# A change to a kernel

A Trainium2 kernel in raw Bass. Each change is traced through the code before it is run; then its result is given, and at the end why.

## The inputs

From the reference program:

~~~python
kernel_name = 'mk_cond_seq_d4_seqx_r4_11be6b'
~~~

The reference program's inputs, by name, type and shape:

~~~text
x: float32 [16, 256, 288]
cond_1152: float32 [16, 288]
L0_cond_P: float32 [288, 64]
L0_cond_W: float32 [2016, 288]
L0_cond_b: float32 [2016]
L1_cond_W_qkv: float32 [288, 864]
L1_cond_b_qkv: float32 [864]
L1_cond_W_proj: float32 [288, 288]
L1_cond_b_proj: float32 [288]
L1_cond_W_fc1: float32 [288, 1152]
L1_cond_b_fc1: float32 [1152]
L1_cond_W_fc2: float32 [1152, 288]
L1_cond_b_fc2: float32 [288]
L1_cond_W_ada: float32 [288, 1728]
L1_cond_b_ada: float32 [1728]
L2_cond_qkv_w: float32 [288, 864]
L2_cond_qkv_b: float32 [864]
L2_cond_out_w: float32 [288, 288]
L2_cond_out_b: float32 [288]
L2_cond_w1: float32 [288, 1152]
L2_cond_b1: float32 [1152]
L2_cond_w2: float32 [1152, 288]
L2_cond_b2: float32 [288]
L2_cond_ada_w: float32 [288, 1728]
L2_cond_ada_b: float32 [1728]
L3_cond_w_qkv: float32 [288, 864]
L3_cond_b_qkv: float32 [864]
L3_cond_w_proj: float32 [288, 288]
L3_cond_b_proj: float32 [288]
L3_cond_w_fc1: float32 [288, 1152]
L3_cond_b_fc1: float32 [1152]
L3_cond_w_fc2: float32 [1152, 288]
L3_cond_b_fc2: float32 [288]
L3_cond_w_ada: float32 [288, 1728]
L3_cond_b_ada: float32 [1728]
~~~

## The kernel

This version passes the check below. Parts that the changes do not touch are left out, as marked.

~~~python
from contextlib import ExitStack
import concourse.bass as bass
from concourse import mybir
F32 = mybir.dt.float32
F32R = mybir.dt.float32r
ALU = mybir.AluOpType
ACT = mybir.ActivationFunctionType
AX = mybir.AxisListType
P = 128
B, T, C = 16, 256, 288
R = 64
L = 3
# ... lines 13 to 15 left out
FF = 4 * C
# ... lines 17 to 23 left out
GATE_START = 4 * MOD_WIDTH
ADA = GATE_START + 2 * C
NG = H // 4
NF = FF // P
# ... lines 28 to 31 left out
QK_USES, UP_USES = 3, 5
# ... lines 33 to 36 left out
SKEW_COLS = 256
# ... lines 38 to 44 left out
def prepare(nc, dram, keep, early):
    mods, ident = keep["mods"], keep["ident"]
    with ExitStack() as ctx:
# ... lines 48 to 53 left out
        GATE_PART = 2 * C // TILES
# ... lines 55 to 220 left out
        def _(sp):
            sp.dma_start(p_nat[:, :, :], dram["p_nat"]).then_inc(s_p, 16)
            sp.dma_start(cond[:, :, :], dram["cond_t"]).then_inc(s_cond, 16)
            for n in range(4):
                part = slice(n * 1024, (n + 1) * 1024)
                sp.dma_start(w_rot[n][0:KC, :, :], dram["w_rot"][0:KC, :, part]).then_inc(s_wrot[n], 16)
                sp.dma_start(w_rot[n][KC:KC + 1, NCH - 1, :], dram["w_rot"][KC:KC + 1, NCH - 1, part]).then_inc(s_wrot[n], 16)
# ... lines 228 to 247 left out
            for s in range(B):
                if s == 10:
                    sp.wait_ge(s_rows, 2 * L)
                    for k in range(TILES):
                        part = slice(k * GATE_PART, (k + 1) * GATE_PART)
                        sp.dma_start(dram["gate_scratch"][:, :, part].rearrange("l b c -> b l c"),
# ... lines 254 to 283 left out
        def _(act):
# ... lines 285 to 323 left out
            def high_weights(n):
                act.wait_ge(early["s_stage"][n], 16)
                for high, _, full in early["conversion"](n, slice(0, early["pieces"][n]["rows"])):
                    last = A(high, full, ACT.Copy)
                last.then_inc(early["s_v_high"], 2)
            def skew_out(q):
                act.wait_ge(s_skew_ps, q + 1)
                at = q // 2 * SKEW_COLS
                A(v_rot[:, q, :], ada_ps[:, q % 2, at:at + SKEW_COLS], ACT.Copy).then_inc(s_v, 1)
# ... lines 333 to 380 left out
            for k in range(PHASES):
# ... lines 382 to 400 left out
                if k in (6, 7, 8):
                    high_weights(k - 6)
# ... lines 403 to 422 left out
        def _(pe):
# ... lines 424 to 455 left out
            def skew(q):
# ... lines 457 to 461 left out
                at = q // 2 * SKEW_COLS
                for c in range(NCH):
                    k = KC + (c == NCH - 1)
                    for i in range(TILES):
                        last = mm(ada_ps[32 * i:32 * i + B, q % 2, at:at + SKEW_COLS], silu_c[0:k, c, :],
# ... lines 467 to 494 left out
            def high_powers():
                pe.wait_ge(s_power, 2)
                for n in range(NPAIR):
                    at = n % 4 * 2 * R
                    last = halves((ps_a, ps_b)[n // 4][:, at:at + 2 * R], powers[:, n, 1, :],
# ... lines 500 to 502 left out
            def square(f):
# ... lines 504 to 506 left out
                for i, n in enumerate(pairs):
                    for m in range(2):
                        at = (2 * i + m) * R
                        last = halves(bank[:, at:at + R], ef[:, n, 1 - m, :], ef[:, n, m, :])
                last.then_inc(s_square_ps, 1)
            def modulation_rows(l):
# ... lines 513 to 515 left out
                for c in range(NCH):
# ... lines 517 to 520 left out
                    for i in range(TILES):
                        at = GATE_START + i * GATE_PART
                        last = mm(ada_ps[32 * i:32 * i + B, 1, 0:GATE_PART], silu_c[0:k, c, :], w_ada[0:k, l % 2, c, at:at + GATE_PART],
# ... lines 524 to 615 left out
        def _(dve):
# ... lines 617 to 818 left out
            def low_weights(n):
                dve.wait_ge(early["s_v_high"], 2 * n + 2)
                for high, low_part, full in early["conversion"](n, early["pieces"][n]["low_rows"]):
                    last = V.tensor_tensor(low_part, full, high.bitcast(F32), ALU.subtract)
                last.then_inc(early["s_v_low"], 2)
            low_weights(0)
# ... lines 825 to 828 left out
            low_weights(1)
            dve.wait_ge(s_fc_ps, 1)
            V.tensor_copy(f_c[:, :, :].rearrange("p n c -> p (n c)"), ps_a[:, :]).then_inc(s_fc, 1)
            low_weights(2)
# ... lines 833 to 853 left out
            for t in range(2):
                for out, part in ((x_hat[:, t, 0:C], x_in[:, t, :]),
                                  (x_hat[:, t, C:MOD_WIDTH].rearrange("p (n c) -> p n c", n=2),
                                   x_in[:, t, 2 * P:C].unsqueeze(1).to_broadcast([P, 2, C - 2 * P]))):
                    V.tensor_scalar(out, part, mean_var[:, t, 0:1], rstd[:, 1, t:t + 1], ALU.subtract, ALU.mult)\
# ... lines 859 to 861 left out
def layers(nc, dram, keep):
    dram["sum_scratch"] = nc.dram_tensor("sum_scratch", (4, 2 * 512), F32, kind="Internal").ap()
    ident, mods = keep["ident"], keep["mods"]
    with ExitStack() as ctx:
# ... lines 866 to 869 left out
        SLOTS, NP = 3, 9
# ... lines 871 to 884 left out
        s_raw = sem("s_raw")
        s_w_high = sem("s_w_high")
        s_w_low = sem("s_w_low")
# ... lines 888 to 913 left out
        s_v_ps = sem("s_v_ps")
# ... lines 915 to 935 left out
        s_up = sem("s_up")
# ... lines 937 to 941 left out
        s_x_st = sem("s_x_st")
# ... lines 943 to 958 left out
        def staged(n):
            p = pieces[n]
            if n >= NP:
                return up_raw[p["view"]] if p["name"] == "w_up" else down_raw[p["view"]]
            part = staging[0:p["rows"], n % SLOTS, 0:p["cols"]]
            return part.rearrange("p (a c) -> p a c", c=C) if p["name"] in ("w_out", "w_down") else part
# ... lines 965 to 973 left out
        def conversion(n, rows, part=None):
# ... lines 975 to 977 left out
            blocks = slice(0, 6) if part is None else slice(0, 5) if part == "qk" else slice(5, 6)
            return list(zip(qkv_order(p["high"][rows], False), qkv_order(p["low"][rows], False),
                            qkv_order(staged(n)[rows], True)))[blocks]
        def stage(engine, l, n):
            src = dram[pieces[n]["name"]][bass.ds(l, 1)]
            if pieces[n]["name"] == "b_down":
# ... lines 984 to 992 left out
        w_out = [sb(f"w_out{i}", [P, NG, C], F32R) for i in range(2)]
        b_down = sb("b_down", [P, C], F32R)
# ... lines 995 to 1018 left out
            return raw, sb(f"{name}1", shape, F32R)
        w_up = [sb("w_up0", [P, 3, FF], F32R)]
        up_raw, up_low = in_place("w_up", [P, 2, FF])
        w_up.append(up_low)
        w_down = [sb("w_down0", [P, NF, C], F32R)]
        down_raw, down_low = in_place("w_down", [P, NF, C])
        w_down.append(down_low)
        hidden = [sb(f"hidden{i}", [P, NF, T], F32R) for i in range(2)]
        g_full = sb("g_full", [P, 2, 512])
        scores = [ctx.enter_context(nc.psum_tensor(f"scores{i}", [P, 2, 2, T], F32)) for i in range(2)]
        pv_ps = ctx.enter_context(nc.psum_tensor("pv_ps", [P, 512], F32))
        mlp2_ps = ctx.enter_context(nc.psum_tensor("mlp2_ps", [P, 512], F32))
        att_ps = ctx.enter_context(nc.psum_tensor("att_ps", [P, 512], F32))
        mlp_ps = ctx.enter_context(nc.psum_tensor("mlp_ps", [P, 512], F32))
        qk_bank = (att_ps, mlp_ps, att_ps)
        token_bank = (mlp_ps, mlp2_ps)
        up_bank = (mlp_ps, mlp2_ps)
        block = ctx.enter_context(nc.Block())
        PIECES_A, PIECES_B = 16 * 9, 16 * 15
        PRE_EXP, PRE_PV, G_PRE, PRE2, PRE = 2, 2, 2, 2, 1
        TRS = 2
        def qk_rows_of(m):
            return QK_ROWS if m < 2 else 3 * PAIR
        pieces += [groups("w_out", w_out, n, 2) for n in range(2)]
        pieces += [chunks("w_up", w_up, 2, slice(n * 384, n * 384 + 384)) for n in range(3)]
        bias_rows = b_down[0:R // 2 + 1, :]
        pieces += [piece("b_down", bias_rows, bias_rows, slice(R // 2, R // 2 + 1), None, R // 2 + 1, C)]
        assert len(pieces) == NP
        pieces += [chunks("w_up", w_up, c, slice(0, FF)) for c in range(2)]
# ... lines 1048 to 1061 stand in the diff
            prologue()
            half_step(0, 0)
            with engine.Fori(0, L - 1) as l:
                half_step(l, 1)
                with engine.Fori(2, B - 2) as b:
                    half_step(l, b)
                half_step(l, B - 2)
                half_step(l, B - 1)
                half_step(l + 1, 0)
            half_step(L - 1, 1)
            with engine.Fori(2, B - 2) as b:
                half_step(L - 1, b)
            half_step(L - 1, B - 2)
            half_step(L - 1, B - 1)
            epilogue()
        def neighbours(l, b):
            start = isinstance(l, int) and isinstance(b, int) and l == 0 and b == 0
            final = isinstance(l, int) and isinstance(b, int) and l == L - 1
            return not start, not (final and b >= B - 1), not (final and b >= B - 2)
        def at(b, n):
            return isinstance(b, int) and b == n
        @block.sync
        def _(sp):
            def hold(semaphore, value):
                sp.wait_ge(semaphore, value)
                sp.sem_inc(s_tick[0], 1)
            sp.sem_inc(s_stack_a, 16)
            sp.sem_inc(s_stack_b, 16)
            sp.sem_inc(s_xin, 16)
            sp.wait_ge(s_out_st, 16 * B)
            sp.sem_inc(s_x_st, 16 * B)
            gate_rows = dram["gate_scratch"].rearrange("l b c -> (l b) c")
            def load_x_in(it, b):
                hold(s_xhat_a, 4 * it)
                hold(s_x_st, 16 * it + 16)
                sp.dma_start(x_in[:, :, :], dram["out"][b]).then_inc(s_xin, 16)
            def into_stack(j, part, src, rows, units, signal):
                sp.dma_start(q_stack[PAIR * j:PAIR * j + PAIR, units, :].bitcast(F32),
                             qk[part][rows, src, :].bitcast(F32)).then_inc(signal, 16)
            def head_into_stack(j, par, part, src, row, units, signal, key=True):
                dest = slice(PAIR * j + HD * par, PAIR * j + HD * par + HD)
                stack = k_stack[dest, units, par, :] if key else q_stack[dest, units, :]
                sp.dma_start(stack.bitcast(F32), qk[part][row:row + HD, src, :].bitcast(F32)).then_inc(signal, 16)
# ... lines 1105 to 1123 left out
                hold(s_neg, it + 1 + PRE)
                sp.dma_start(q_stack[PAIR_ROWS:PAIR_ROWS + 1, :, :].bitcast(F32),
                             neg_max[0:H // 2, :].bitcast(F32)).then_inc(s_neg_st, 16)
            def raw_weights(name, tile, l, free, count, order):
                hold(free, count)
                hold(s_raw, 32 * l + 16 * order)
                sp.dma_start(tile, dram[name][bass.ds(l, 1)].rearrange("l p a c -> (l p) a c")[:, 0:tile.shape[1], :])\
                  .then_inc(s_raw, 16)
            def store(it, b):
                hold(s_x_out, 2 * it + 2 + PRE2)
                sp.dma_start(dram["out"][b], x_out[:, :, :]).then_inc(s_x_st, 16)
            def gate(it, tile, which, signal, free, count):
                hold(free, count)
                row = gate_rows[bass.ds(it, 1), which * C:(which + 1) * C]
                sp.dma_start(tile[:, :], row.rearrange("a c -> (a c)").partition_broadcast(P)).then_inc(signal, 16)
            def prologue():
                load_x_in(1, 1)
                sp.wait_ge(s_kinit, 6)
                stacks(0, first=True)
                negated_maxima(0)
            def half_step(l, b):
                it = l * B + b
                before, after, after_next = neighbours(l, b)
                if at(b, 1):
                    raw_weights("w_down", down_raw[:, :, :], l, s_down, 2 * (it - 1) + PRE, 1)
                hold(s_x_one, 2 * it + PRE)
                sp.dma_start(x_mid[:, :, :], dram["out"][b]).then_inc(s_xmid, 16)
                gate(it, gate_a, 0, s_gate_a, s_proj_gated, 2 * it + PRE)
                if after_next:
# ... lines 1153 to 1160 stand in the diff
                if before:
                    store(it - 1, (b - 1) % B if isinstance(b, int) else b - 1)
            def epilogue():
                store(L * B - 1, B - 1)
            whole_run(sp, prologue, half_step, epilogue)
            sp.wait_ge(s_x_st, 16 * B * (L + 1))
        @block.gpsimd
        def _(pool):
            tt = nc.gpsimd.tensor_tensor
            for sm in (s_x_one, s_o_lo, s_hlo_m):
                pool.sem_inc(sm, PRE)
            pool.sem_inc(s_x_out, PRE2)
            pool.sem_inc(s_g_lo, G_PRE)
            def inverse_deviation(order, it):
                pool.wait_ge(s_var[order], 2 * it + 2)
                pool.sem_inc(s_tick[1], 1)
                nc.gpsimd.tensor_scalar(rstd[:, 0, :], mean_var[:, :, 1], EPS, None, ALU.add).then_inc(s_pow[order], 1)
                pool.wait_ge(s_pow[order], it + 1)
                tt(rstd[:, 1, :], rstd[:, 0, :], minus_half[:, :], ALU.pow).then_inc(s_rstd[order], 1)
            def low(out, full, high, signal):
                tt(out, full, high.bitcast(F32), ALU.subtract).then_inc(signal, 1)
            def low_weights(name, l, which=None, last_layer=False):
                for n in OF[name] if which is None else [OF[name][k] for k in which]:
                    p = pieces[n]
                    rows = p["low_rows"]
                    pool.wait_ge(s_w_high, converted(n, l))
                    for high, low_part, full in conversion(n, rows):
                        last = tt(low_part, full, high.bitcast(F32), ALU.subtract)
                    last.then_inc(s_w_low, 1)
                    follower = (l, n + SLOTS) if n + SLOTS < NP else (l + 1, n % SLOTS)
                    pool.wait_ge(s_w_low, converted(n, l))
                    if n >= NP:
                        continue
                    if n + SLOTS < NP or not last_layer:
                        stage(pool, *follower)
            def stage_behind(l, which, part, last_layer=False):
                for n in which:
                    pool.wait_ge(s_v_low, converted_by_vector(n, part, l))
                    if n + SLOTS < NP:
                        stage(pool, l, n + SLOTS)
                    elif not last_layer:
                        stage(pool, l + 1, n % SLOTS)
            def attention_low(it):
                pool.wait_ge(s_h_a, NCH * it + NCH)
                pool.wait_ge(s_hhi_a, NCH * it + NCH)
                low(h_att[1][:, :, :], h_full[:, 0:2, :], h_att[0][:, 0:2, :], s_hlo_a)
                rows = slice(C - 2 * P, 2 * (C - 2 * P))
                pool.wait_ge(s_hlo_a, it + 1)
                low(h_att[0][rows, 2, :], h_full[rows, 2, :], h_att[0][rows, 2, :], s_hst_a)
                pool.wait_ge(s_hst_a, it + 1)
            def prologue():
                stage_behind(0, OF["w_in"], "v")
                attention_low(0)
                inverse_deviation(0, 1)
                low_weights("w_out", 0)
                attention_low(1)
            def half_step(l, b):
                it = l * B + b
                before, after, after_next = neighbours(l, b)
                if before:
                    add_attention(it - 1)
# ... lines 1222 to 1229 stand in the diff
                    inverse_deviation(0, it + 2)
                if at(b, 0) and before:
                    low_weights("w_out", l)
                if before:
                    for n in range(UP_USES):
                        hidden_low(it - 1, n)
                if at(b, 1):
                    stage_behind(l, OF["b_down"], "down", last_layer)
                if at(b, B - 1) and after:
                    stage_behind(l + 1, OF["w_in"], "v")
                for half in range(2):
                    pool.wait_ge(s_o, 2 * it + half + 1)
                    tt(o_full[:, half, :], o_full[:, half, :], inv_sum[:, half, :], ALU.mult).then_inc(s_o_norm, 1)
                for half in range(2):
                    pool.wait_ge(s_o_norm, 2 * it + half + 1)
                    low(o_att[1][:, half, :], o_full[:, half, :], o_att[0][:, half, :], s_o_lo)
                if before:
                    add_mlp(it - 1, 0)
                if after_next:
                    attention_low(it + 2)
                if before:
                    add_mlp(it - 1, 1)
                if at(b, 0):
                    low_weights("w_up_raw", l, (0,))
            def add_attention(it):
                pool.wait_ge(s_xmid, 16 * it + 16)
                for t in range(2):
                    pool.wait_ge(s_proj_gated, 2 * it + t + 1 + PRE)
                    tt(x_one[:, t, :], x_mid[:, t, :], gated[:, t, :], ALU.add).then_inc(s_x_one, 1)
# ... lines 1259 to 1261 left out
            def hidden_low(it, n):
                tiles = slice(2 * n, min(2 * n + 2, NF))
                width = (tiles.stop - tiles.start) * T
                pool.wait_ge(s_gelu, 2 * (UP_USES * it + n + 1))
                low(hidden[1][:, tiles, :].rearrange("p a t -> p (a t)"), g_full[:, n % 2, 0:width],
                    hidden[0][:, tiles, :].rearrange("p a t -> p (a t)"), s_g_lo)
            def add_mlp(it, t):
                pool.wait_ge(s_down_gated, 2 * it + t + 1 + PRE2)
                if t == 0:
                    pool.wait_ge(s_x_st, 16 * it + 16 * B)
                tt(x_out[:, t, :], x_one[:, t, :], gated[:, t, :], ALU.add).then_inc(s_x_out, 1)
            def epilogue():
                it = L * B - 1
                add_attention(it)
                inverse_deviation(1, it)
                mlp_low(it)
                for n in range(UP_USES):
                    hidden_low(it, n)
                for t in range(2):
                    add_mlp(it, t)
            whole_run(pool, prologue, half_step, epilogue)
        @block.scalar
        def _(act):
            act.sem_inc(s_exp, PRE_EXP)
            act.sem_inc(s_neg, PRE)
            act.sem_inc(s_neg_st, 16)
            act.sem_inc(s_v, PRE)
            act.sem_inc(s_o_full, PRE)
            evict = nc.scalar.activation
            def high_weights(name, l, which=None):
                for n in OF[name] if which is None else [OF[name][k] for k in which]:
                    if n < NP:
                        act.wait_ge(s_stage[n % SLOTS], 16 * (l * (NP // SLOTS) + n // SLOTS + 1))
                    else:
                        act.wait_ge(s_raw, 32 * l + 16)
# ... lines 1297 to 1302 stand in the diff
                        act.wait_ge(s_hlo_a, a_before)
                        act.wait_ge(s_hst_a, a_before)
                    if m_before is not None:
                        act.wait_ge(s_hlo_m, m_before + PRE)
                        act.wait_ge(s_hhi_m, 3 * m_before)
                act.wait_ge(s_v_ps, 2 * it + PRE)
                for c in chunks:
                    act.wait_ge(s_tr_a, TRS * it + c // 2 + 1)
                    rows = P if c < 2 else KC
                    bank = att_ps if c < 2 else pv_ps
                    for tile, done in ((h_full, s_h_a), (h_att[0], s_hhi_a)):
                        evict(tile[0:rows, c, :], bank[0:rows, (c % 2) * T:(c % 2 + 1) * T], ACT.Identity,
                              scale=mods[0:rows, 2, c, bass.ds(it, 1)], bias=mods[0:rows, 0, c, bass.ds(it, 1)])\
                            .then_inc(done, 1)
            def qk_high(it, n):
                act.wait_ge(s_qk_ps, QK_USES * it + n + 1)
                if n == 0:
                    act.wait_ge(s_stack_a, PIECES_A * it + 16)
                    act.wait_ge(s_stack_b, PIECES_B * it + 16)
                tiles = slice(2 * n, min(2 * n + 2, QK_TILES))
                rows = qk_rows_of(2 * n)
                width = (tiles.stop - tiles.start) * T
                evict(qk[0][0:rows, tiles, :].rearrange("p a t -> p (a t)"), qk_bank[n][0:rows, 0:width], ACT.Copy)\
                    .then_inc(s_qk_hi, 1)
            def v_evict(it, kt):
                act.wait_ge(s_v_ps, 2 * it + kt + 1 + PRE)
                if kt == 0:
                    act.wait_ge(s_pv, NG * it + PRE_PV)
                evict(v_sb[:, kt, :, 0:HD], att_ps[:, 0:C].rearrange("p (h d) -> p h d", d=HD), ACT.Copy)\
# ... lines 1332 to 1359 left out
                act.wait_ge(s_inv, it + 1)
                act.dma_start(dram["inv_scratch"].rearrange("i (j e) -> (i j) e", e=32), inv_few[:, :])\
                  .then_inc(s_inv_st, 16)
            def spread_inverse(it, parts):
                act.wait_ge(s_inv_st, 16 * it + 16)
                for i in parts:
                    act.dma_start(inv_sum[32 * i:32 * i + 32, :, :].rearrange("d h t -> d (h t)"),
                                  dram["inv_scratch"][i].partition_broadcast(32)).then_inc(s_inv_ld, 16)
            def gelu(it, n):
                act.wait_ge(s_up, UP_USES * it + n + 1 + PRE)
                act.wait_ge(s_g_lo, UP_USES * it + max(n - 1, 0) + G_PRE)
                if n == 0:
                    act.wait_ge(s_down, 2 * it + PRE)
                tiles = slice(2 * n, min(2 * n + 2, NF))
                width = (tiles.stop - tiles.start) * T
                bank = up_bank[n % 2]
                evict(g_full[:, n % 2, 0:width], bank[:, 0:width], ACT.Gelu_apprx_tanh).then_inc(s_gelu, 1)
                evict(hidden[0][:, tiles, :].rearrange("p a t -> p (a t)"), bank[:, 0:width], ACT.Gelu_apprx_tanh)\
                    .then_inc(s_gelu, 1)
            def prologue():
                act.wait_ge(s_init, 5)
                attention_modulate(0, (0, 1, 2), None, None)
                for n in range(QK_USES):
                    qk_high(0, n)
                for kt in range(2):
                    v_evict(0, kt)
                attention_modulate(1, (0, 1, 2), 1, None)
                high_weights("w_out", 0)
            def half_step(l, b):
# ... lines 1389 to 1397 stand in the diff
                    if n < 2:
                        exponentials(it, n)
                for u in range(2, 5):
                    exponentials(it, u)
                    if at(b, 0) and before and u == 3:
                        act.wait_ge(s_proj, 2 * it + PRE)
                        high_weights("w_out", l)
                exponentials(it, 5)
                copy_o(it, 0)
                exponentials(it, 6)
                exponentials(it, 7)
                if before:
                    load_table(ACT.Gelu_apprx_tanh)
                copy_o(it, 1)
                if after:
                    v_evict(it + 1, 0)
                gather_sums(it)
                if before:
                    gelu(it - 1, 0)
                load_sums(it)
                if before:
                    gelu(it - 1, 1)
                if after:
                    v_evict(it + 1, 1)
                if before:
                    for n in range(2, UP_USES):
                        gelu(it - 1, n)
                        if n == 2:
                            store_inverse(it)
                        if n == 3:
                            spread_inverse(it, (0, 1))
                    spread_inverse(it, (2, 3))
                    load_table(ACT.Exp)
                else:
                    store_inverse(it)
                    spread_inverse(it, range(4))
                if after_next:
                    attention_modulate(it + 2, (0, 1, 2), None if before else it + 2, it if before else None)
                if at(b, 0):
                    high_weights("w_up_raw", l, (0,))
            def epilogue():
                it = L * B - 1
                for n in range(UP_USES):
                    gelu(it, n)
            whole_run(act, prologue, half_step, epilogue)
        @block.tensor
        def _(pe):
            mm = nc.tensor.matmul
            pe.sem_inc(s_st, PRE)
            pe.sem_inc(s_down, PRE)
            pe.sem_inc(s_pv, PRE_PV)
            for sm in (s_v_ps, s_up, s_max_ps, s_proj):
                pe.sem_inc(sm, PRE)
            pe.sem_inc(s_tr_m, PRE)
            def split(out, high, low_part, weights, steps, start=True, stop=True):
                n, total = 0, 3 * len(steps)
                for s in steps:
                    a, c = s
                    for left, w in ((high, 0), (high, 1), (low_part, 0)):
                        last = mm(out, a(left), c(weights[w]), start=start and n == 0, stop=stop and n == total - 1)
                        n += 1
                return last
            def channel_steps(w, h):
                for c in range(2):
                    for i, j in ((0, 0), (0, 1), (1, 0)):
                        yield w[i][:, c, :], h[j][:, c, :]
                yield w[0][0:STACK, 2, :], h[0][0:STACK, 2, :]
            def transposes(it, bank, chunks, done):
# ... lines 1466 to 1506 left out
            def values(it, kt):
# ... lines 1508 to 1514 left out
                last.then_inc(s_v_ps, 1)
# ... lines 1516 to 1529 left out
            def maxima_transposes(it, after):
                pe.wait_ge(s_max, 8 * it + 8)
                pe.wait_ge(s_hhi_a, NCH * (it + 2 if after else it + 1))
# ... lines 1533 to 1559 left out
            def projection(it, t):
# ... lines 1561 to 1563 left out
                split(token_bank[t][:, 0:C], o_att[0], o_att[1], w_out,
                      [(lambda o, g=g: o[:, g // 2, (g % 2) * T + t * P:(g % 2) * T + (t + 1) * P],
                        lambda w, g=g: w[:, g, :]) for g in range(NG)]).then_inc(s_proj, 1)
            def up(it, n):
# ... lines 1568 to 1573 left out
                else:
                    pe.wait_ge(s_gelu, 2 * (UP_USES * it + n - 1))
                for m in range(2 * n, min(2 * n + 2, NF)):
                    for count, (w, h) in enumerate(channel_steps(w_up, h_mlp)):
                        last = mm(up_bank[n % 2][:, (m % 2) * T:(m % 2 + 1) * T], w[:, m * P:(m + 1) * P], h,
                                  start=count == 0, stop=count == 6)
                last.then_inc(s_up, 1)
            def down(it, t, part):
                if part == 0:
                    if t == 0:
                        pe.wait_ge(s_gelu, 2 * (UP_USES * it + UP_USES))
                    mm(token_bank[t][:, 0:C], ones[:, :], b_down[:, :], start=True, stop=False)
                tiles = range(3 * part, 3 * part + 3)
                pe.wait_ge(s_g_lo, UP_USES * it + tiles[-1] // 2 + 1 + G_PRE)
                last = split(token_bank[t][:, 0:C], hidden[0], hidden[1], w_down,
                             [(lambda h, m=m: h[:, m, t * P:(t + 1) * P], lambda w, m=m: w[:, m, :]) for m in tiles],
                             start=False, stop=part == 2)
                if part == 2:
                    last.then_inc(s_down, 1)
            def weights_ready(name, l, part=None):
                n = OF[name].stop - 1
                if part is None:
                    pe.wait_ge(s_w_low, converted(n, l))
                else:
                    pe.wait_ge(s_v_low, converted_by_vector(n, part, l))
            def prologue():
                attention_transposes(0, v_before=False)
                pe.wait_ge(s_init, 5)
                weights_ready("w_in", 0, "v")
# ... lines 1603 to 1609 left out
            def half_step(l, b):
                it = l * B + b
                before, after, after_next = neighbours(l, b)
                if before:
                    if at(b, 1):
                        weights_ready("w_out", l)
                    projection(it - 1, 0)
                maxima_transposes(it, after)
                if before:
                    projection(it - 1, 1)
                if after and at(b, B - 1):
                    weights_ready("w_in", l + 1, "qk")
                for n in range(3):
                    if after:
                        qk_tiles(it + 1, n, m_between=before)
                    shifted_unit(it, n)
                shifted_unit(it, 3)
                if before:
                    mlp_transposes(it - 1, after)
                shifted_unit(it, 4)
                weighted_values(it, 0)
                weighted_values(it, 1)
                shifted_unit(it, 5)
                shifted_unit(it, 6)
                if after and at(b, B - 1):
                    weights_ready("w_in", l + 1, "v")
                if after:
                    values(it + 1, 0)
                shifted_unit(it, 7)
# ... lines 1639 to 1645 stand in the diff
                if before:
                    up(m, 1)
                if after:
                    values(it + 1, 1)
                if before:
                    for n in range(2, UP_USES):
                        if after and n == UP_USES - 1:
                            score_unit(it + 1, 0)
                        up(m, n)
                elif after:
                    score_unit(it + 1, 0)
                if after:
                    score_unit(it + 1, 1)
                if after_next:
                    attention_transposes(it + 2)
                if at(b, 1):
                    weights_ready("b_down", l, "down")
                for n in range(6):
                    if before:
                        down(m, n // 3, n % 3)
                    if after and n < 5:
                        score_unit(it + 1, n + 2)
                    if after and n == 4:
                        score_unit(it + 1, 7)
            def epilogue():
                it = L * B - 1
                projection(it, 0)
                projection(it, 1)
                mlp_transposes(it, False)
                for n in range(UP_USES):
                    up(it, n)
                for t in range(2):
                    for part in range(3):
                        down(it, t, part)
            whole_run(pe, prologue, half_step, epilogue)
        @block.vector
        def _(dve):
# ... lines 1683 to 1686 left out
            nc.vector.memset(b_down[:, :].bitcast(F32), 0.0).then_inc(s_init, 1)
# ... lines 1688 to 1698 left out
            def x_hats(order, it, x_tile, done):
                dve.wait_ge(s_var[order], 2 * it + 2)
                dve.wait_ge(s_rstd[order], it + 1)
                for t in range(2):
                    for out, part in ((x_hat[:, t, 0:C], x_tile[:, t, :]),
                                      (x_hat[:, t, C:MOD_WIDTH].rearrange("p (n c) -> p n c", n=2),
                                       x_tile[:, t, 2 * P:C].unsqueeze(1).to_broadcast([P, 2, C - 2 * P]))):
                        nc.vector.tensor_scalar(out, part, mean_var[:, t, 0:1], rstd[:, 1, t:t + 1],
                                                ALU.subtract, ALU.mult).then_inc(done, 1)
            def attention_norm(it):
                def ready(t):
                    if t == 0:
                        dve.wait_ge(s_xin, 16 * it + 16)
                norm(0, it, x_in, ready, s_xhat_a)
            def high(h, it, done):
                low_rows = slice(C - 2 * P, 2 * (C - 2 * P))
                nc.vector.tensor_copy(h[0:KC, 2, :], h_full[0:KC, 2, :]).then_inc(done, 1)
                nc.vector.tensor_copy(h[:, 0:2, :], h_full[:, 0:2, :]).then_inc(done, 1)
                dve.wait_ge(done, 3 * it + 1)
                tt(h[low_rows, 2, :], h_full[low_rows, 2, :], h[low_rows, 2, :].bitcast(F32), ALU.subtract)\
                    .then_inc(done, 1)
            def qk_low(it, n):
                dve.wait_ge(s_qk_hi, QK_USES * it + n + 1)
                tiles = slice(2 * n, min(2 * n + 2, QK_TILES))
                rows = qk_rows_of(2 * n)
                width = (tiles.stop - tiles.start) * T
                tt(qk[1][0:rows, tiles, :].rearrange("p a t -> p (a t)"), qk_bank[n][0:rows, 0:width],
                   qk[0][0:rows, tiles, :].rearrange("p a t -> p (a t)").bitcast(F32), ALU.subtract)\
                    .then_inc(s_qk_lo, 1)
            def convert_weights(l, which, part):
                for n in which:
# ... lines 1730 to 1736 stand in the diff
                for n in which:
                    dve.wait_ge(s_v_high, converted_by_vector(n, part, l))
                    for high, low_part, full in conversion(n, pieces[n]["low_rows"], part):
                        last = tt(low_part, full, high.bitcast(F32), ALU.subtract)
                    last.then_inc(s_v_low, 1)
            def unit_max(it, u):
                dve.wait_ge(s_score, 8 * it + u + 1)
                if u == 0:
                    dve.wait_ge(s_max_ps, it + PRE)
                nc.vector.tensor_reduce(out=maxima[:, :, :, u], in_=scores[u % 2][:, :, :, :],
                                        axis=AX.X, op=ALU.max).then_inc(s_max, 1)
            def inverse(it):
                dve.wait_ge(s_sum, 16 * it + 16)
                nc.vector.reciprocal(inv_few[:, :], sums[:, :]).then_inc(s_inv, 1)
            def normalise(it):
                dve.wait_ge(s_inv_ld, 64 * it + 64)
                dve.wait_ge(s_proj, 2 * it + PRE)
                for half in range(2):
                    tt(o_att[0][:, half, :], o_full[:, half, :], inv_sum[:, half, :], ALU.mult).then_inc(s_o, 1)
            def gate_projection(it):
                dve.wait_ge(s_gate_a, 16 * it + 16)
                for t in range(2):
                    dve.wait_ge(s_proj, 2 * it + t + 1 + PRE)
                    dve.wait_ge(s_x_out, 2 * it - 1 + t + PRE2)
                    tt(gated[:, t, :], token_bank[t][:, 0:C], gate_a[:, :], ALU.mult).then_inc(s_proj_gated, 1)
            def mlp_norm(it):
                norm(1, it, x_one, lambda t: dve.wait_ge(s_x_one, 2 * it + t + 1 + PRE), s_xhat_m)
            def mlp_modulate(it, h_before):
                dve.wait_ge(s_hlo_a, h_before)
                for c in range(NCH):
# ... lines 1767 to 1770 left out
                    nc.vector.tensor_scalar(h_full[0:rows, c, :], bank[0:rows, (c % 2) * T:(c % 2 + 1) * T],
                                            mods[0:rows, 3, c, bass.ds(it, 1)], mods[0:rows, 1, c, bass.ds(it, 1)],
                                            ALU.mult, ALU.add).then_inc(s_h_m, 1)
            def mlp_high(it):
                dve.wait_ge(s_h_m, NCH * it + NCH)
                dve.wait_ge(s_up, UP_USES * it + PRE)
# ... lines 1777 to 1786 left out
                dve.wait_ge(s_tr_a, TRS)
                x_hats(0, 1, x_in, s_xhat_a)
                for u in range(8):
                    unit_max(0, u)
            def half_step(l, b):
                it = l * B + b
                before, after, after_next = neighbours(l, b)
                if before:
                    gate_projection(it - 1)
                    mlp_norm(it - 1)
                if after:
                    qk_low(it + 1, 0)
                if before:
                    dve.wait_ge(s_tr_a, TRS * (it + 2 if after else it + 1))
                    x_hats(1, it - 1, x_one, s_xhat_m)
                if after:
                    qk_low(it + 1, 1)
                    qk_low(it + 1, 2)
                if before:
                    mlp_modulate(it - 1, it + 2 if after else it + 1)
                    mlp_high(it - 1)
                if after_next:
                    attention_norm(it + 2)
                if after_next:
                    dve.wait_ge(s_tr_a, TRS * (it + 2))
                    dve.wait_ge(s_tr_m, TRS * it + PRE)
                    x_hats(0, it + 2, x_in, s_xhat_a)
                if at(b, 1):
                    convert_weights(l, OF["w_down"], "down")
# ... lines 1816 to 1825 stand in the diff
                    if u == 3:
                        normalise(it)
                    if u == 5 and before:
                        gate_down(it - 1, 0)
                    if after:
# ... lines 1831 to 1836 stand in the diff
                mlp_norm(it)
                dve.wait_ge(s_tr_a, TRS * (it + 1))
                x_hats(1, it, x_one, s_xhat_m)
                mlp_modulate(it, it + 1)
                mlp_high(it)
                gate_down(it, 0)
                gate_down(it, 1)
            whole_run(dve, prologue, half_step, epilogue)
def _in_chunks(np, weight, bias):
    n = weight.shape[1]
    out = np.zeros((KC + 1, NCH, n), weight.dtype)
    out[0:KC] = weight.reshape(NCH, KC, n).transpose(1, 0, 2)
    out[KC, NCH - 1] = bias
    return out
def _stacked(np, weight, bias):
    tail = weight[2 * P:]
    out = np.zeros((P, 3, weight.shape[1]), weight.dtype)
    out[:, 0], out[:, 1] = weight[0:P], weight[P:2 * P]
    out[0:STACK, 2] = np.concatenate([tail, tail, tail, bias[None], bias[None]])
    return out
def _modulation(np, weight, bias):
    columns = []
    for k in MOD_KINDS:
        columns += list(range(k * C, k * C + 2 * P)) + 3 * list(range(k * C + 2 * P, (k + 1) * C))
    columns += list(range(2 * C, 3 * C)) + list(range(5 * C, 6 * C))
    return _in_chunks(np, weight[:, columns], bias[columns])
def _by_head(np, weight, bias):
    out = np.zeros((P, NG, C), weight.dtype)
    for g in range(NG):
# ... lines 1866 to 1869 left out
_LAYERS = [
    dict(qkv=("L1_cond_W_qkv", "L1_cond_b_qkv"), out=("L1_cond_W_proj", "L1_cond_b_proj"),
         up=("L1_cond_W_fc1", "L1_cond_b_fc1"), down=("L1_cond_W_fc2", "L1_cond_b_fc2"),
         ada=("L1_cond_W_ada", "L1_cond_b_ada")),
    dict(qkv=("L2_cond_qkv_w", "L2_cond_qkv_b"), out=("L2_cond_out_w", "L2_cond_out_b"),
         up=("L2_cond_w1", "L2_cond_b1"), down=("L2_cond_w2", "L2_cond_b2"),
         ada=("L2_cond_ada_w", "L2_cond_ada_b")),
    dict(qkv=("L3_cond_w_qkv", "L3_cond_b_qkv"), out=("L3_cond_w_proj", "L3_cond_b_proj"),
         up=("L3_cond_w_fc1", "L3_cond_b_fc1"), down=("L3_cond_w_fc2", "L3_cond_b_fc2"),
         ada=("L3_cond_w_ada", "L3_cond_b_ada")),
]
def _layout(np, inputs):
# ... lines 1882 to 1888 left out
    b_down = np.zeros((L, R // 2 + 1, C), f)
    for n, w in enumerate(_LAYERS):
        b_down[n, [0, R // 2]] = a[w["down"][1]]
    pick = lambda key, lay: np.stack([lay(np, a[w[key][0]], a[w[key][1]]) for w in _LAYERS])
    return {
# ... lines 1894 to 1900 left out
        "w_out": pick("out", _by_head),
        "w_up": pick("up", _stacked),
        "w_down": np.stack([a[w["down"][0]].reshape(NF, P, C).transpose(1, 0, 2) for w in _LAYERS]),
        "b_down": b_down,
# ... lines 1905 to 1929 left out
    arrays, dram = {}, {}
    for name, a in _layout(_np, inputs).items():
        arrays[f"in_{name}"] = _np.ascontiguousarray(a)
        dram[name] = nc.dram_tensor(f"in_{name}", a.shape, _mybir.dt.from_np(a.dtype), kind="ExternalInput").ap()
# ... lines 1934 to 1938 left out
~~~

## The check

Each version is built for the chip and then run in the instruction-level simulator with its race detector on. The run must end, and the outputs must be finite and agree with the reference within bounds. A version can fail by a data race, a semaphore race, a deadlock, NaN or inf, wrong values, a read of memory that it has not written, or a refusal by the build. The simulator fills memory that was never written with NaN and refuses most reads of bytes that still belong to an earlier tile. The race detector takes semaphore waits and drains, with what follows from them, as order. Queue order serves between TensorE's matmuls and transposes, except in the row-tile case below; on another engine it does not order a compute instruction's write after an earlier compute instruction's read, whatever the distance. It also counts as data races, when nothing orders them, two engines on one PSUM bank and 32-partition quadrant, reads included; two matmuls from different row tiles of one tiling mode into one bank and quadrant; and two Pool instructions in which different Q7 cores both read or both write the same 16 partitions, the cores being counted from each operand's start partition. A wait on an engine's compute instruction covers its earlier compute instructions. Most reads of SBUF or PSUM bytes last written under another tensor's name are refused, padding included.

## Change 1, to the kernel above

~~~diff
--- before.py
+++ after.py
@@ -1048,14 +1048,15 @@
         pieces += [groups("w_down", w_down, n, 3) for n in range(3)]
         OF = {name: range(a, b) for name, a, b in (("w_in", 0, 3), ("w_out", 3, 5), ("w_up", 5, 8), ("b_down", 8, 9),
                                                    ("w_up_raw", 9, 11), ("w_down", 11, 14))}
-        BY_VECTOR = [*((n, "down") for n in OF["w_down"]), *((n, "down") for n in OF["b_down"]),
+        UP_BY_VECTOR = [OF["w_up_raw"][1], *OF["w_up"]]
+        BY_VECTOR = [*((n, "up") for n in UP_BY_VECTOR), *((n, "down") for n in OF["w_down"]), *((n, "down") for n in OF["b_down"]),
                      *((n, "qk") for n in OF["w_in"]), *((n, "v") for n in OF["w_in"])]
-        BY_OTHERS = [*OF["w_out"], *OF["w_up_raw"], *OF["w_up"]]
+        BY_OTHERS = [*OF["w_out"], OF["w_up_raw"][0]]
         def converted(n, l):
             return len(BY_OTHERS) * l + BY_OTHERS.index(n) + 1
         def converted_by_vector(n, part, l):
             ahead = 2 * len(OF["w_in"])
-            if part == "down":
+            if part in ("up", "down"):
                 return len(BY_VECTOR) * l + ahead + BY_VECTOR.index((n, part)) + 1
             return len(BY_VECTOR) * (l - 1) + ahead + BY_VECTOR.index((n, part)) + 1
         def whole_run(engine, prologue, half_step, epilogue):
@@ -1153,8 +1154,6 @@
                     load_x_in(it + 2, (b + 2) % B if isinstance(b, int) else b + 2)
                 if after:
                     stacks(it + 1)
-                if at(b, 0):
-                    raw_weights("w_up", up_raw[:, :, :], l, s_up, UP_USES * it + PRE, 0)
                 if after:
                     negated_maxima(it + 1)
                 gate(it, gate_f, 1, s_gate_f, s_down_gated, 2 * it + PRE2)
@@ -1222,8 +1221,7 @@
                     inverse_deviation(1, it - 1)
                 last_layer = isinstance(l, int) and l == L - 1
                 if at(b, 1):
-                    low_weights("w_up_raw", l, (1,))
-                    low_weights("w_up", l, last_layer=last_layer)
+                    stage_behind(l, OF["w_up"], "up", last_layer)
                 if before:
                     mlp_low(it - 1)
                 if after_next:
@@ -1297,6 +1295,11 @@
                     for high, _, full in conversion(n, slice(0, pieces[n]["rows"])):
                         last = evict(high, full, ACT.Copy)
                     last.then_inc(s_w_high, 1)
+            def load_up(l, it):
+                act.wait_ge(s_up, UP_USES * it + PRE)
+                act.wait_ge(s_x_st, 16 * B)
+                act.dma_start(up_raw[:, :, :], dram["w_up"][bass.ds(l, 1)].rearrange("l p a c -> (l p) a c")[:, 0:2, :])\
+                   .then_inc(s_raw, 16)
             def attention_modulate(it, chunks, a_before, m_before):
                 if 0 in chunks:
                     if a_before is not None:
@@ -1389,9 +1392,6 @@
                 it = l * B + b
                 before, after, after_next = neighbours(l, b)
                 negate_maxima(it)
-                if at(b, 1):
-                    high_weights("w_up_raw", l, (1,))
-                    high_weights("w_up", l)
                 for n in range(3):
                     if after:
                         qk_high(it + 1, n)
@@ -1639,7 +1639,8 @@
                 m = it - 1
                 if before:
                     if at(b, 1):
-                        weights_ready("w_up", l)
+                        weights_ready("w_up", l, "up")
+                        pe.wait_ge(s_w_low, converted(OF["w_up_raw"][0], l))
                     up(m, 0)
                 weighted_values(it, 2)
                 weighted_values(it, 3)
@@ -1730,7 +1731,7 @@
                     if n < NP:
                         dve.wait_ge(s_stage[n % SLOTS], 16 * (l * (NP // SLOTS) + n // SLOTS + 1))
                     else:
-                        dve.wait_ge(s_raw, 32 * l + 32)
+                        dve.wait_ge(s_raw, 32 * l + (16 if part == "up" else 32))
                     for high, _, full in conversion(n, slice(0, pieces[n]["rows"]), part):
                         last = nc.vector.tensor_copy(high, full)
                     last.then_inc(s_v_high, 1)
@@ -1816,10 +1817,8 @@
                 if at(b, B - 2) and after_next:
                     dve.wait_ge(s_qk_ps, QK_USES * (it + 2))
                     convert_weights(l + 1, OF["w_in"], "qk")
-                if at(b, B - 1) and after:
-                    dve.wait_ge(s_v_ps, 2 * it + 2 + PRE)
+                    dve.wait_ge(s_v_ps, 2 * (it + 1) + 2 + PRE)
                     convert_weights(l + 1, OF["w_in"], "v")
-                inverse(it)
                 if at(b, 1):
                     convert_weights(l, OF["b_down"], "down")
                 for u in range(8):
@@ -1831,6 +1830,8 @@
                         unit_max(it + 1, u)
                 if before:
                     gate_down(it - 1, 1)
+                if at(b, 0):
+                    convert_weights(l, UP_BY_VECTOR, "up")
             def epilogue():
                 it = L * B - 1
                 gate_projection(it)
~~~

### Trace

Step 1. The hunks in order.
- Tables: `UP_BY_VECTOR` is piece 10 plus pieces 5, 6, 7. `BY_VECTOR` grows and `BY_OTHERS` shrinks to pieces 3, 4, 9. `converted_by_vector` takes "up" as it takes "down".
- Sync half_step: the `raw_weights("w_up", ...)` call at b = 0 goes. It touched up_raw, s_raw, s_up.
- Pool half_step: at b = 1 two `low_weights` calls become `stage_behind(l, OF["w_up"], "up", last_layer)`. This touches s_v_low and the staging slots.
- Scalar: a new function `load_up(l, it)` is defined. It touches s_up, s_x_st, up_raw, s_raw.
- Scalar half_step: at b = 1 two `high_weights` calls go (s_w_high).
- Tensor: `weights_ready("w_up", l, "up")` and a wait on s_w_low replace one wait.
- Vector `convert_weights`: the s_raw count is 16 for "up", 32 otherwise.
- Vector half_step: the "v" conversion moves from b = B-1 into the b = B-2 branch with a new s_v_ps count, and `inverse(it)` goes.
- Vector half_step end: at b = 0, `convert_weights(l, UP_BY_VECTOR, "up")`.

Step 2. Do the new counts agree with the order of work? `OF["w_up_raw"]` is range(9, 11), so index [1] is 10 and [0] is 9, both legal at build. `BY_VECTOR` holds 4 up, 3 w_down, 1 b_down, 3 qk and 3 v entries, 14 in all, with ahead = 6. For l = 0, piece 10 counts 7, pieces 5, 6, 7 count 8, 9, 10, w_down 11 to 13, b_down 14. The vector queue runs up at b = 0, then w_down and b_down at b = 1, then qk and v, so index order equals issue order. `BY_OTHERS` gives w_out 1 and 2, and piece 9 is 3 at l = 0. Pool and scalar run w_out and then w_up_raw (0,), also in that order. The counts hold.

Step 3. Can `conversion(n, rows, "up")` fail at build? The printed end gives `slice(5, 6)` for any part besides None and "qk", over `qkv_order`. Lines 975 to 977 are left out. The passing code calls `conversion` for w_out with part None and for w_down with "down", and neither is a q/k/v piece, so the unseen branch cannot depend on "down" alone; whether it admits "up" is not printed. This leaves a small doubt about the build.

Step 4. Who fills up_raw now? The sync call that did it is removed. The replacement is

`act.dma_start(up_raw[:, :, :], dram["w_up"]...).then_inc(s_raw, 16)`

inside `load_up`. Is `load_up` called? The diff contains the name once, at its `def`. The scalar prologue calls `attention_modulate`, `qk_high`, `v_evict` and `high_weights("w_out", 0)`. The scalar half_step, as printed, begins with `negate_maxima(it)` and goes straight to `for n in range(3):`, and ends with `high_weights("w_up_raw", l, (0,))`. The epilogue calls `gelu` only. Lines left out are unchanged from the earlier version, where the name did not exist, so they cannot call it. `load_up` is never emitted.

Step 5. What does that do to s_raw? The printed incrementers are `raw_weights` and `load_up`. The one remaining `raw_weights` call is w_down at b = 1, order 1, which first does `hold(s_raw, 32 * l + 16 * order)`, that is s_raw >= 16 at l = 0. With no w_up load, s_raw stays 0. The scalar queue at b = 0 runs `act.wait_ge(s_raw, 32 * l + 16)` for piece 9, and the vector queue waits for 16 before piece 10. All three wait for a 16 that nothing supplies. This is a certain hang, no schedule excepted.

Step 6. What of `inverse(it)`? Its function is

`nc.vector.reciprocal(inv_few[:, :], sums[:, :]).then_inc(s_inv, 1)`

and the removed line was its call in half_step. The remaining printed half_step has, after the conversions, the loop over u with `normalise(it)`, `gate_down`, `unit_max(it + 1, u)`, then `gate_down(it - 1, 1)` and the new up conversion. No line calls `inverse` there. Trace it = 0: b = 0 has before False, so scalar takes the `else` branch, `store_inverse(0)`, whose printed line is `act.wait_ge(s_inv, it + 1)`, s_inv >= 1. Nothing raises it. The unseen part of the vector prologue (within lines 1777 to 1786) was passing with the per-iteration call in place, and could not serve every later it. Scalar stops there.

Step 7. Does the stop spread? `spread_inverse` sits behind it on the scalar queue, so s_inv_ld stays 0. The vector queue runs unit_max for u = 0, 1, 2 and at u = 3 enters `normalise(0)`, which waits s_inv_ld >= 64. It stops there, so s_o never rises, and Pool stops at `pool.wait_ge(s_o, 2 * it + half + 1)`. This hang is met in the first half_step, before the s_raw wait of Step 5.

Step 8. Does anything fail earlier as a race? Before the stop, the changed code adds no instruction: the up conversion comes after the u loop, the moved "v" conversion belongs to b = 14, and the new Pool and tensor waits belong to b = 1. At it = 0 the lost reciprocal removes accesses to inv_few and sums without adding one. No new pair of accesses is executed.

Step 9. The moved s_v_ps wait, briefly. At b = 14 it asks 2 * (it + 1) + 2 + PRE, which `values(it + 1, 1)` supplies in the tensor half_step of the same it. That comes after `up(m, 1)`, which needs the vector's earlier `mlp_high(it - 1)` and not its later `unit_max`. No cycle is visible there, and the place is not reached.

Step 10. Weighing. Two independent waits lack any increment: s_inv in `store_inverse(0)` and s_raw in three queues. The first is met in the first half_step on every schedule. The build doubt of Step 3 is small, and no race precedes the stop. The forecast is that the run stops with engines waiting for ever. The rest reads as an incomplete edit of a real kernel, not a stub.

Verdict before the run: it deadlocks (chance of passing: 2 in 100).

### Result

The version deadlocked.

~~~text
DeadlockException: Deadlock detected!
simulate(): machine quiescent with 21 timeline(s) still parked — deadlock:
  The program has branches, so an instruction said to be still to come may never run.
  Core 0: ACT is stuck at I-4616 (DMACopy, kernel.py:1364): s_inv (Sem152) is 0 and m
~~~

## Trying a fix

Step 6 found it: ACT's DMACopy I-4616 in `store_inverse` meets s_inv (Sem152) at 0; the message is cut after that. Among 21 parked timelines, only ACT is printed. Step 4's uncalled `load_up` needs mending too: call it after the gelus, before piece 9's high conversion.

~~~diff
--- before.py
+++ after.py
@@ -1432,4 +1432,6 @@
                     store_inverse(it)
                     spread_inverse(it, range(4))
+                if at(b, 0):
+                    load_up(l, it)
                 if after_next:
                     attention_modulate(it + 2, (0, 1, 2), None if before else it + 2, it if before else None)
@@ -1820,4 +1822,5 @@
                     dve.wait_ge(s_v_ps, 2 * (it + 1) + 2 + PRE)
                     convert_weights(l + 1, OF["w_in"], "v")
+                inverse(it)
                 if at(b, 1):
                     convert_weights(l, OF["b_down"], "down")
~~~

`inverse(it)` supplies one s_inv increment per iteration, and `load_up` supplies the first 16 of each layer's 32 on s_raw. By its place, the last gelu has already seen the same s_up count, so no cycle arises there. The remaining risk is the early "v" conversion waiting before `inverse(it)`, and a hidden race on up_raw or staging. Both orders appear closed in the printed code, so a pass is likely. Chance of passing: 80 in 100.

The patched version passed the check.

The pass confirms that both missing producers are supplied: `inverse(it)` for s_inv and one `load_up` a layer for s_raw. It cures the fault rather than quieting it; neither hunk was tested alone, and the patched version was not run on a chip. The forecast's "the last gelu has already seen the same s_up count" fails at it = 0, where no gelu precedes and PRE suffices. Its "Both orders appear closed in the printed code" said too much: part of `values` and part of the in-place set-up of up_raw are left out, so on those two points the pass is the support. Nothing of the change is given up beyond its deletion of `inverse(it)`.

## Why change 1 failed

A wait for a count not yet reached passes only if instructions that the program really emits raise its semaphore to that count; a function that is defined and not called emits nothing. The rule comes from the code and the message. Before the change, a half_step call in each iteration and the sync queue's `raw_weights` call once a layer supplied the two counts.

A chip would hang as well: the Trainium skill's page "Debugging Trainium Hangs" lists unsatisfiable semaphore waits as a cause.

The trace in hindsight. Step 6 decided it, and it holds. Steps 4 and 5 describe a second fault that the first run stopped short of. No run showed it alone; it rests on the printed calls and waits.

The counts of Step 2 recount: 6 ahead, then 7 to 14 for layer 0.

Step 3 rested on left-out lines of `conversion`; the simulator ran, so the build accepted "up". Step 9 leaned on unseen lines of `values`; the patched version keeps that moved wait, now ahead of `inverse(it)`, and does not hang there in the simulator. The exact stopping point on the vector queue in Step 7 is not shown by the printed message.

To carry over. When a change deletes or moves blocks in a raw semaphore kernel, list each deleted call's increments and find a surviving call for every wait that needs them; for a new helper that replaces a producer, check that some line calls it.
